# A change to a kernel

A Trainium2 kernel in raw Bass. Each change is traced through the code before it is run; then its result is given, and at the end why.

## The inputs

From the reference program:

~~~python
kernel_name = 'mk_adj_resnorm_d4_adj_r2_d7a6da'
~~~

The reference program's inputs, by name, type and shape:

~~~text
x: float32 [128, 64, 256]
adj: float32 [128, 64, 64]
nodemask: bool [128, 64]
L0_gnn_W_qkv: float32 [256, 1536]
L0_gnn_W_out: float32 [512, 256]
L0_gnn_b_out: float32 [256]
L1_gnn_W: float32 [256, 512]
L2_gnn_W1: float32 [512, 256]
L2_gnn_b1: float32 [512]
L2_gnn_gamma: float32 [512]
L2_gnn_beta: float32 [512]
L2_gnn_W2: float32 [256, 512]
L2_gnn_b2: float32 [256]
L3_gnn_Wqk: float32 [256, 256]
L3_gnn_bqk: float32 [256]
L3_gnn_Wl: float32 [256, 256]
L3_gnn_bl: float32 [256]
L3_gnn_Wr: float32 [256, 256]
L3_gnn_Wd: float32 [256, 1]
L3_gnn_bd: float32 [256]
~~~

## The kernel

This version passes the check below. Parts that the changes do not touch are left out, as marked.

~~~python
from contextlib import ExitStack
import concourse.bass as bass
from concourse import mybir
ALU = mybir.AluOpType
ACT = mybir.ActivationFunctionType
AX = mybir.AxisListType
F32 = mybir.dt.float32
F32R = mybir.dt.float32r
BF16 = mybir.dt.bfloat16
U8 = mybir.dt.uint8
P = 128
N = 64
D = 256
B = 128
H = 8
DH = 64
HID = 512
T = 4
GRP = B * N // (T * P)
TOK = T * P
C = D // P
HP = H // 2
HC = HID // P
NBIAS = HID + 3 * D
EPS_LN = 1e-5
# ... lines 26 to 50 stand in the diff
for _key, (_b, _c) in BANK.items():
    _prev = (_c - 1) % PER_BANK[_b]
    BEFORE[_key] = (_b, next(k for k, v in BANK.items() if v == (_b, _prev)), 1 if _c == 0 else 0)
# ... lines 54 to 60 left out
PER = {
# ... lines 62 to 70 left out
    "g_ready": 1, "meanT_ready": 1, "gT_ready": 1,
    "sum1_ready": 2, "stats1": 4, "mv1": 4, "var1": 2, "rstd1": 2, "x2_ready": 2,
# ... lines 73 to 79 stand in the diff
}
def graph_layers(nc, x, x_t, adj, adj_row0, mask_rows, wqkv, w_out, b_out, w_mean_t, w1_t, b1, gamma_c, beta_c, w2_t, b2,
                 wqk_t, bqk_c, wl_t, bl, wr_t, wd_r, bd_r, ident_c, ones3_c, mrow_c, out):
    with ExitStack() as ctx:
        def sb(name, shape, dt=F32):
            return ctx.enter_context(nc.sbuf_tensor(name, shape, dt))
        def split(name, shape):
            return [sb(name + "_hi", shape, F32R), sb(name + "_lo", shape, F32R)]
# ... lines 88 to 103 left out
        bias3 = sb("bias3", [96, NBIAS], BF16)
        bout = sb("bout", [P, D])
        wd = sb("wd", [P, D])
        bd = sb("bd", [P, D])
# ... lines 108 to 116 left out
        xTin = sb("xTin", [P, C, TOK])
        xT = split("xT", [P, C, TOK])
# ... lines 119 to 127 left out
        smax = sb("smax", [P, T, 2 * HP])
# ... lines 129 to 131 left out
        pT = sb("pT", [P, 2, HP, P])
        oT = split("oT", [P, HP, 2 * P])
        adjB = sb("adjB", [P, T, P])
        edge = sb("edge", [P, T, P], BF16)
        deg = sb("deg", [P, T])
# ... lines 137 to 139 left out
        meanT = sb("meanT", [P, T, P])
# ... lines 141 to 150 left out
        gT = sb("gT", [P, T, P])
# ... lines 152 to 155 left out
        agg3 = aggT
        spT = split("spT", [P, C, TOK])
        xgT = spT
# ... lines 159 to 166 stand in the diff
        simsum = sb("simsum", [P, T])
        simeps = sb("simeps", [P, T])
        simrec = sb("simrec", [P, T])
        xl = [sb(f"x{i + 1}", [P, T, D]) for i in range(3)]
# ... lines 171 to 177 left out
        def flat(ap):
            return ap.rearrange("p t n -> p (t n)")
# ... lines 180 to 185 left out
        biasrow = probf[0:1, HC * D:HC * D + HID + 2 * D]
        trow = flat(meanT[0:1, :, :])[:, 0:D]
        rem = [flat(gmat[0:1, :, :]), flat(gT[0:1, :, :])]
        bank = [ctx.enter_context(nc.psum_tensor(f"bank{i}", [P, 512], F32)) for i in range(8)]
        SEM = {n: ctx.enter_context(nc.semaphore(n)) for n in PER}
# ... lines 191 to 193 left out
        bias_in = ctx.enter_context(nc.semaphore("bias_in"))
        t_full = ctx.enter_context(nc.semaphore("t_full"))
        t_ready = ctx.enter_context(nc.semaphore("t_ready"))
        bias_ready = ctx.enter_context(nc.semaphore("bias_ready"))
# ... lines 198 to 202 left out
        def count(sem, g, k, back=0):
            n = g * PER[sem] + (k - back * PER[sem])
            return (zero_ready, 4) if isinstance(n, int) and n <= 0 else (SEM[sem], n)
        def apart(eng, g):
            if not isinstance(g, int):
                eng.sem_inc(parted, 1)
        def unit(k):
            return prob[:, k - k % 2:k - k % 2 + 2, :, k % 2, :]
        def rows_of(ap):
            return ap.rearrange("p t h n -> p (t h) n")
        def bank_of(fill, i):
            return bank[BANK[(fill, i)][0]]
        def filled(fill, i, g, back=0):
            b, c = BANK[(fill, i)]
            n = g * PER_BANK[b] + (c + 1 - back * PER_BANK[b])
            return (zero_ready, 4) if isinstance(n, int) and n <= 0 else (full[b], n)
        def emptied(fill, i, g):
            b, (f, j), back = BEFORE[(fill, i)]
            if f in ("s_even", "s_odd"):
                return count("shift_ready", g, 2 * j + 1 + (f == "s_odd"), back)
            return count(READ_OUT[f], g, j + 1, back)
# ... lines 224 to 239 stand in the diff
        adj_g = adj.rearrange("(g t h) n m -> g (h n) t m", t=T, h=2)
        adj_h = adj.rearrange("(g t h) n m -> g h n t m", t=T, h=2)
        mask_g = mask_rows.rearrange("a (g n) -> g a n", n=T * (P + N))
        block = ctx.enter_context(nc.Block())
        @block.sync
        def _(sp):
            sp.dma_start(mcst[:, :], mrow_c).then_inc(early_in, 16)
# ... lines 247 to 263 stand in the diff
                    sp.wait_ge(*count("meanA_ready", b, 1, 1))
                    sp.wait_ge(*count("sim_ready", b, 1, 1))
                    if isinstance(b, int) and b == 0:
                        sp.wait_ge(zero_ready, 1)
                    for h in range(2):
                        sp.dma_start(adjB[h * N:(h + 1) * N, :, h * N:(h + 1) * N],
                                     adj_h[b, h]).then_inc(SEM["adjB_in"], 16)
            def store(b):
# ... lines 272 to 278 stand in the diff
            for dst, src in ((raw_2, w2_t), (raw_o, w_out), (raw_m, w_mean_t), (raw_1, w1_t), (raw_qk, wqk_t),
                             (raw_lr[:, 0:C, :], wl_t), (raw_lr[:, C:2 * C, :], wr_t)):
# ... lines 281 to 291 stand in the diff
        @block.gpsimd
        def _(pool):
            pool.memset(adjB[:, :, :], 0.0).then_inc(zero_ready, 1)
            pool.memset(negh[:, :], -0.5).then_inc(zero_ready, 1)
# ... lines 296 to 323 stand in the diff
                                   ALU.add).then_inc(SEM["xb_ready"], 1)
            def inv_root(g, layer, name, lo, hi, k):
                pool.wait_ge(*count(f"mv{name}", g, hi))
                n = "_h" if layer == 4 else str(layer)
                apart(pool, g)
                pool.tensor_scalar(var[layer][:, lo:hi], mv[layer][:, lo:hi, 1], EPS_LN, None,
                                   ALU.add).then_inc(SEM[f"var{n}"], 1)
# ... lines 331 to 333 left out
            def graph_a(g, i):
                pool.wait_ge(*count("rdeg_ready", g, 1))
                pool.wait_ge(*count("adjB_in", g, 32))
                pool.wait_ge(*filled("meanT", 0, g, 1))
                pool.tensor_tensor(meanA[:, :, :], adjB[:, :, :],
                                   rdeg[:, :].rearrange("p (t a) -> p t a", a=1).broadcast_to([P, T, P]),
                                   ALU.mult).then_inc(SEM["meanA_ready"], 1)
            def graph_b(g, i):
                pool.wait_ge(*count("be_ready", g, 1))
                pool.wait_ge(*count("ht_ready", g, 1))
# ... lines 344 to 358 stand in the diff
                return ap.rearrange("(a n) -> a n", a=1).broadcast_to([n, ap.shape[0]])
            act.dma_start(gam[:, :], gamma_c).then_inc(bias_in, 16)
            act.dma_start(bet[:, :], beta_c).then_inc(bias_in, 16)
            act.dma_start(biasrow[:, 0:HID], row(b1, 1)).then_inc(bias_in, 16)
            act.dma_start(biasrow[:, HID:HID + D], row(b2, 1)).then_inc(bias_in, 16)
            act.dma_start(biasrow[:, HID + D:HID + 2 * D], row(bl, 1)).then_inc(bias_in, 16)
            act.dma_start(bout[:, :], row(b_out)).then_inc(bias_in, 16)
            act.dma_start(wd[:, :], row(wd_r)).then_inc(bias_in, 16)
            act.dma_start(bd[:, :], row(bd_r)).then_inc(bias_in, 16)
            def split(g, i):
                for c in range(C):
                    act.wait_ge(*count("xT_in", g, 32))
                    act.wait_ge(*filled("v", T - 1, g, 1))
                    act.activation(xT[0][:, c, :], xTin[:, c, :], ACT.Copy).then_inc(SEM["xT_hi"], 1)
            def copy_out(g, fill, i, dst, ready, func=ACT.Copy, **kw):
                act.wait_ge(*filled(fill, i, g))
                src = bank_of(fill, i)
                act.activation(dst, src[:, :], func, **kw).then_inc(SEM[ready], 1)
            def mixmat(g, i):
                act.wait_ge(*count("adjA_in", g, 16))
                act.activation(expA[:, :, :], adjA[:, :, :], ACT.Exp, scale=-1.0).then_inc(SEM["expA_ready"], 1)
            def val(g, i):
                act.wait_ge(*filled("v", i, g))
                src = bank_of("v", i)[:, :].rearrange("n (p e d) -> n e p d", e=2, d=DH)
                for gr in range(2):
# ... lines 384 to 394 stand in the diff
                ins = act.activation(oT[0][:, :, (i % 2) * P:(i % 2 + 1) * P],
                                     src[:, :].rearrange("p (a n) -> p a n", a=HP), ACT.Copy)
                ins.then_inc(SEM["oT_hi"], 1)
            def graph_a(g, i):
                act.wait_ge(*filled("ht", 0, g))
                src = bank_of("ht", 0)
                ins = act.activation(flat(hT0[:, :, :]), src[:, 0:T * P // 2].bitcast(BF16), ACT.Copy)
                ins.then_inc(SEM["ht_ready"], 1)
            def up(g, i):
                copy_out(g, "up", i, r[:, i, :], "relu_ready", ACT.Relu)
# ... lines 405 to 424 stand in the diff
                "turn3": lambda g, i: copy_out(g, "turn3", i, xgT[0][:, i, :], "turn3_hi"),
# ... lines 426 to 432 stand in the diff
            def setup(ins):
                done[0] += 1
# ... lines 435 to 440 left out
            def split_weight(pair, src):
                setup(dve.tensor_copy(pair[0][:, :, :], src))
                dve.tensor_tensor(pair[1][:, :, :], src, pair[0][:, :, :].bitcast(F32),
                                  ALU.subtract).then_inc(weights_ready, 1)
            dve.wait_ge(qkv_in, 16 * 3 * C)
# ... lines 446 to 448 left out
            def other_weights():
                dve.wait_ge(weights_in, 16 * 9)
                dve.wait_ge(bias_in, 16 * 8)
                dve.wait_ge(t_full, 1)
                dve.tensor_copy(trow, bank[7][0:1, 0:D]).then_inc(t_ready, 1)
# ... lines 454 to 460 left out
            def wide(ap, n):
                return ap.rearrange("p (t a) -> p t a", a=1).broadcast_to([ap.shape[0], ap.shape[1], n])
            def low_part(g, fill, i, lo, hi, name):
# ... lines 464 to 467 left out
                dve.tensor_tensor(lo, src, hi.bitcast(F32), ALU.subtract).then_inc(SEM[f"{name}_lo"], 1)
            def low_chunk(pair, fill, name):
                return lambda g, i: low_part(g, fill, i, pair[1][:, i, :], pair[0][:, i, :], name)
# ... lines 471 to 485 stand in the diff
                for t in range(lo, hi):
                    dve.wait_ge(*count(f"stats{n}", g, t + 1))
                    apart(dve, g)
                    dve.bn_aggr(mv[layer][:, t, :], stats[layer][:, t, :]).then_inc(SEM[f"mv{n}"], 1)
            def scale(g, layer, src, dst, lo, hi, ready, k):
                n = "_h" if layer == 4 else str(layer)
                dve.wait_ge(*count(f"rstd{n}", g, k + 1))
                for t in range(lo, hi):
# ... lines 494 to 500 stand in the diff
                                         .broadcast_to([4, T, P]), op0=ALU.max, op1=ALU.mult)\
# ... lines 502 to 507 stand in the diff
                ins.then_inc(SEM["mm_ready"], 1)
                dve.wait_ge(*count("expA_ready", g, 1))
                dve.wait_ge(*count("adjA_in", g, 16))
                dve.tensor_tensor(mix[:, :, :], expA[:, :, :], adjA[:, :, :], ALU.add).then_inc(SEM["mix_sum"], 1)
                dve.wait_ge(*count("mm_ready", g, 1))
# ... lines 513 to 530 stand in the diff
                dve.tensor_reduce(ssum[:, k, :], rows_of(u), AX.X, ALU.add).then_inc(SEM["sum_ready"], 1)
                dve.wait_ge(*count("sum_ready", g, k + 1))
                dve.tensor_scalar(ssc[:, k, :], ssum[:, k, :], 1.0 / MIX, None, ALU.mult).then_inc(SEM["rsum_ready"], 1)
                dve.wait_ge(*count("rsum_ready", g, 2 * k + 1))
                dve.reciprocal(srec[:, k, :], ssc[:, k, :]).then_inc(SEM["rsum_ready"], 1)
                dve.wait_ge(*count("rsum_ready", g, 2 * k + 2))
                dve.tensor_tensor(rows_of(u), rows_of(u), wide(srec[:, k, :], N), ALU.mult)\
                   .then_inc(SEM["prob_ready"], 1)
                dve.wait_ge(*count("prob_ready", g, k + 1))
                dve.wait_ge(*count("mix_ready", g, 1))
                t = k - k % 2
                dve.tensor_tensor(u, u, mix[:, t:t + 2, :].rearrange("p t (a n) -> p t a n", a=1)
                                  .broadcast_to([P, 2, HP, N]), ALU.add).then_inc(SEM["attn_ready"], 1)
            def out0(g, i):
                lo, hi = 2 * i, 2 * i + 2
                dve.wait_ge(*filled("out0", i, g))
                src = bank_of("out0", i)
                dve.wait_ge(*count("xb_ready", g, 1))
# ... lines 549 to 555 stand in the diff
                dve.tensor_scalar(edge[:, :, :], adjB[:, :, :], 0.0, None, ALU.not_equal).then_inc(SEM["edge_ready"], 1)
                dve.tensor_reduce(deg[:, :], adjB[:, :, :], AX.X, ALU.add).then_inc(SEM["deg_ready"], 1)
                dve.wait_ge(*count("deg_ready", g, 1))
                dve.tensor_scalar(degm[:, :], deg[:, :], 1e-6, None, ALU.max).then_inc(SEM["degmax"], 1)
                dve.wait_ge(*count("degmax", g, 1))
                dve.reciprocal(rdeg[:, :], degm[:, :]).then_inc(SEM["rdeg_ready"], 1)
            def graph_b(g, i):
                dve.wait_ge(*filled("cnt", 0, g))
# ... lines 564 to 576 left out
                dve.tensor_tensor(dn[:, :], drec[:, :], dpos[:, :], ALU.mult).then_inc(SEM["dn_ready"], 1)
            def graph_c(g, i):
                dve.wait_ge(*filled("sym", 0, g))
# ... lines 580 to 584 left out
            def mean(g, i):
                lo, hi = 2 * i, 2 * i + 2
                dve.wait_ge(*filled("mean", i, g))
                src = bank_of("mean", i)
                dve.wait_ge(*count("x1_ready", g, 2))
                dve.wait_ge(*count("out_done", g, 32, 1))
                ins = dve.scalar_tensor_tensor(out=flat(xl[1][:, lo:hi, :]), in0=src[:, :], scalar=0.0,
# ... lines 592 to 604 stand in the diff
                    scale(g, 4, r, r, i, i + 1, "h_ready", i)
            def qk(g, i):
                dve.wait_ge(*count("qk_tanh", g, i + 1))
                dve.tensor_scalar(qkT[0][:, i, :], qkraw[:, i, :], 1.0, None, ALU.add).then_inc(SEM["qk_hi"], 1)
                dve.wait_ge(*count("qk_hi", g, i + 1))
                dve.scalar_tensor_tensor(out=qkT[1][:, i, :], in0=qkraw[:, i, :], scalar=1.0,
                                         in1=qkT[0][:, i, :].bitcast(F32), op0=ALU.add,
                                         op1=ALU.subtract).then_inc(SEM["qk_lo"], 1)
            def hyper(g, i):
                lo, hi = 2 * i, 2 * i + 2
                dve.wait_ge(*filled("hyper", i, g))
                src = bank_of("hyper", i)
                dve.wait_ge(*count("x2_ready", g, 2))
                ins = dve.scalar_tensor_tensor(out=flat(xl[2][:, lo:hi, :]), in0=flat(xl[1][:, lo:hi, :]), scalar=2.0,
# ... lines 619 to 632 stand in the diff
                                                 in0=flat(gate[:, 2 * k:2 * k + 2, :]), scalar=1.0,
                                                 in1=flat(xl[2][:, 2 * k:2 * k + 2, :]),
                                                 op0=ALU.add, op1=ALU.mult).then_inc(SEM["xg_ready"], 1)
            def simi(g, i):
                dve.wait_ge(*filled("sim", 0, g))
# ... lines 638 to 642 left out
                dve.tensor_reduce(simsum[:, :], sim[:, :, :], AX.X, ALU.add).then_inc(SEM["simsum"], 1)
                dve.wait_ge(*count("simsum", g, 1))
                dve.tensor_scalar(simeps[:, :], simsum[:, :], 64e-6, None, ALU.add).then_inc(SEM["simeps"], 1)
# ... lines 646 to 648 left out
                dve.tensor_tensor(smat[:, :, :], sim[:, :, :], wide(simrec[:, :], P), ALU.mult).then_inc(SEM["s_ready"], 1)
            def out3(g, i):
                lo, hi = 2 * i, 2 * i + 2
                dve.wait_ge(*filled("out3", i, g))
                src = bank_of("out3", i)
                ins = dve.scalar_tensor_tensor(out=flat(xl[3][:, lo:hi, :]), in0=src[:, :], scalar=0.0,
# ... lines 655 to 673 stand in the diff
            pe.wait_ge(weights_in, 16 * 9)
            pe.wait_ge(bias_in, 16 * 8)
            for c in range(HC):
# ... lines 677 to 691 left out
            def mixmat(g, i):
                pe.wait_ge(*count("mask_rows", g, 2))
                pe.wait_ge(*emptied("mixmat", 0, g))
                dst = bank_of("mixmat", 0)
                apart(pe, g)
                for t in range(T):
                    ins = pe.matmul(dst[:, t * N:(t + 1) * N], mi[:, t, :], mj[:, t, :],
                                    start=True, stop=True)
                now_full(ins, "mixmat", 0)
            def proj(name, w, g, i):
                pe.wait_ge(*count("xT_lo", g, 2))
# ... lines 703 to 705 left out
            def val(g, i):
                pe.wait_ge(*emptied("v", i, g))
                dst = bank_of("v", i)
                now_full(product(dst[:, :], [(tile_of(xT, c, i), chunk(wv, c)) for c in range(C)]), "v", i)
            def score(g, i):
                if isinstance(g, int) and g == 0 and i == 0:
                    pe.wait_ge(weights_ready, 9)
                    pe.wait_ge(bias_ready, 18)
                pe.wait_ge(*count("q_ready", g, HP))
                pe.wait_ge(*count("k_ready", g, HP))
                pe.wait_ge(*emptied("s_odd", i, g))
                dst = [bank_of("s_even", i), bank_of("s_odd", i)]
                apart(pe, g)
                for e in range(2):
                    for k in range(2):
                        pe.matmul(dst[e][:, k * HP * N:(k + 1) * HP * N], mi[:, 2 * i + k, :],
                                  mj[:, 2 * i + k:2 * i + k + 1, :].broadcast_to([4, HP, N]),
                                  start=(k == 0), stop=False, skip_group_check=True)
                ins = None
                for k in range(2):
                    for p in range(HP):
                        for gr in range(2):
                            for e in range(2):
                                tok = slice((2 * i + k) * P + gr * N, (2 * i + k) * P + (gr + 1) * N)
                                col = (k * HP + p) * N
                                ins0, ins = ins, pe.matmul(dst[e][gr * N:(gr + 1) * N, col:col + N],
                                                qT[e * DH:(e + 1) * DH, p, tok], kT[e * DH:(e + 1) * DH, p, tok],
                                                start=False, stop=(k == 1 and p == HP - 1), skip_group_check=True)
                now_full(ins0, "s_even", i)
                now_full(ins, "s_odd", i)
            def turnp(g, i):
# ... lines 737 to 743 left out
            def pv(g, i):
# ... lines 745 to 762 left out
            def out0(g, i):
                pe.wait_ge(*count("oT_lo", g, 2 * i + 2))
                pe.wait_ge(*emptied("out0", i, g))
                two_tiles("out0", i, lambda t: [(tile_of(oT, p, t % 2), chunk(wo, p)) for p in range(HP)])
            def turned(name, g, i, src, ready, n):
                pe.wait_ge(*count(ready, g, n))
# ... lines 769 to 773 left out
            def graph_a(g, i):
                pe.wait_ge(*count("edge_ready", g, 1))
                pe.wait_ge(*emptied("ht", 0, g))
# ... lines 777 to 780 left out
            def graph_b(g, i):
                pe.wait_ge(*count("ht_ready", g, 1))
                pe.wait_ge(*emptied("cnt", 0, g))
# ... lines 784 to 790 left out
            def graph_c(g, i):
                pe.wait_ge(*count("bht_ready", g, 1))
                pe.wait_ge(*emptied("sym", 0, g))
                dst = bank_of("sym", 0)
# ... lines 795 to 800 stand in the diff
                for t in range(T):
                    ins = pe.transpose(dst[:, t * P:(t + 1) * P], meanA[:, t, :], ident[:, :])
                now_full(ins, "meanT", 0)
            def graph_d(g, i):
                pe.wait_ge(*count("g_ready", g, 1))
                pe.wait_ge(*emptied("gT", 0, g))
# ... lines 807 to 817 left out
            def agg(g, i):
                pe.wait_ge(*count("meanT_ready", g, 1))
                gathered("agg", g, i, xl[0], meanT)
            def mean(g, i):
                pe.wait_ge(*count("turn1_lo", g, 2))
                pe.wait_ge(*count("agg_lo", g, 2))
                two_tiles("mean", i, lambda t: [(tile_of(x1T, c, t), chunk(wm, c)) for c in range(C)]
                          + [(tile_of(aggT, c, t), chunk(wm, C + c)) for c in range(C)])
            def spread(g, i):
                pe.wait_ge(*count("x2_ready", g, 2))
                pe.wait_ge(*count("gT_ready", g, 1))
                gathered("spread", g, i, xl[1], gT)
            def up(g, i):
# ... lines 831 to 833 left out
                now_full(product(dst[:, :], [(tile_of(spT, c, i), chunk(w1, c)) for c in range(C)], (0, HID)), "up", i)
            def down(g, i):
                pe.wait_ge(*count("hT_lo", g, HC))
                pe.wait_ge(*emptied("down", i, g))
                two_tiles("down", i, lambda t: [(tile_of(hT, c, t), chunk(w2, c)) for c in range(HC)],
                          (HID + 2 * D, NBIAS))
            def hyper(g, i):
# ... lines 841 to 848 left out
            def qk(g, i):
                pe.wait_ge(*count("turn3_lo", g, 2))
# ... lines 851 to 853 left out
            def simi(g, i):
                pe.wait_ge(*count("qk_lo", g, 2))
                pe.wait_ge(*emptied("sim", 0, g))
# ... lines 857 to 860 left out
            def turn_s(g, i):
                pe.wait_ge(*count("s_ready", g, 1))
                pe.wait_ge(*emptied("turn_s", 0, g))
# ... lines 864 to 870 left out
            def out3(g, i):
                pe.wait_ge(*count("agg3_lo", g, 2))
                pe.wait_ge(*emptied("out3", i, g))
                two_tiles("out3", i, lambda t: [(tile_of(agg3, c, t), chunk(wlr, c)) for c in range(C)]
                          + [(tile_of(xgT, c, t), chunk(wlr, C + c)) for c in range(C)], (HID + D, HID + 2 * D))
            steps = {
# ... lines 877 to 890 stand in the diff
    from concourse import mybir as _mybir
    from concourse.bass_utils import run_bass_kernel_spmd as _run
    a = {k: _np.asarray(v) for k, v in inputs.items()}
# ... lines 894 to 916 left out
    for name, arr in arrays.items():
        arr = _np.ascontiguousarray(arr)
        maps[f"in_{name}"] = arr
        args.append(nc.dram_tensor(f"in_{name}", arr.shape, _mybir.dt.from_np(arr.dtype), kind="ExternalInput").ap())
# ... lines 921 to 924 left out
~~~

## The check

Each version is built for the chip and then run in the instruction-level simulator with its race detector on. The run must end, and the outputs must be finite and agree with the reference within bounds. A version can fail by a data race, a semaphore race, a deadlock, NaN or inf, wrong values, a read of memory that it has not written, or a refusal by the build. The simulator fills memory that was never written with NaN and refuses most reads of bytes that still belong to an earlier tile.

## Change 1, to the kernel above

~~~diff
--- before.py
+++ after.py
@@ -26,25 +26,36 @@
 MIX = 0.33
 BIG = 2.0 ** 120
 SCHEDULE = [
-    ("A", "split", 0), ("A", "mixmat", 0), ("A", "q", 0), ("B", "graph_a", 0), ("B", "turn1", 0), ("B", "turn1", 1),
-    ("A", "q", 1), ("B", "graph_b", 0), ("A", "q", 2), ("B", "graph_c", 0), ("A", "q", 3), ("B", "agg", 0),
-    ("B", "agg", 1), ("B", "graph_d", 0), ("A", "k", 0), ("B", "mean", 0), ("B", "mean", 1),
-    ("A", "k", 1), ("A", "k", 2), ("A", "k", 3), ("B", "spread", 0), ("B", "spread", 1), ("A", "v", 0),
-    ("B", "up", 0), ("B", "up", 1), ("A", "v", 1), ("B", "up", 2), ("B", "up", 3), ("A", "v", 2), ("A", "v", 3),
-    ("A", "score", 0), ("B", "turn_h", 0), ("B", "turn_h", 1), ("B", "turn_h", 2), ("B", "turn_h", 3),
-    ("A", "score", 1), ("B", "down", 0), ("B", "down", 1), ("B", "hyper", 0), ("B", "hyper", 1),
-    ("A", "turnp", 0), ("A", "turnp", 1), ("A", "pv", 0), ("A", "pv", 1), ("A", "turnp", 2), ("A", "turnp", 3),
+    ("B", "turn1", 0), ("B", "turn1", 1), ("A", "q", 2), ("A", "q", 3), ("B", "graph_a", 0), ("A", "mask", 0),
+    ("A", "k", 0), ("B", "graph_b", 0), ("A", "mixmat", 0), ("B", "graph_m", 0), ("A", "k", 1),
+    ("B", "graph_c", 0), ("B", "agg", 0), ("B", "agg", 1), ("B", "graph_d", 0), ("A", "k", 2),
+    ("B", "mean", 0), ("B", "mean", 1), ("A", "k", 3), ("A", "v", 0), ("A", "v", 1),
+    ("B", "spread", 0), ("B", "spread", 1), ("A", "score", 0), ("A", "shift", 0), ("A", "shift", 1),
+    ("B", "up", 0), ("B", "up", 1), ("A", "soft", 0), ("A", "v", 2), ("B", "up", 2), ("A", "soft", 1), ("B", "up", 3),
+    ("A", "v", 3), ("A", "score", 1), ("A", "shift", 2), ("A", "shift", 3),
+    ("B", "turn_h", 0), ("B", "turn_h", 1), ("B", "turn_h", 2), ("B", "turn_h", 3), ("B", "gate", 0),
+    ("N", "split", 0), ("A", "turnp", 0), ("A", "turnp", 1), ("B", "down", 0), ("A", "soft", 2), ("B", "down", 1),
+    ("A", "soft", 3), ("A", "pv", 0), ("B", "hyper", 0), ("B", "hyper", 1), ("A", "pv", 1),
+    ("N", "split_low", 0), ("A", "turnp", 2), ("A", "turnp", 3),
     ("A", "out0", 0), ("B", "turn3", 0), ("B", "turn3", 1), ("A", "pv", 2), ("B", "qk", 0), ("B", "qk", 1),
-    ("A", "pv", 3), ("B", "sim", 0), ("A", "out0", 1), ("B", "turn_s", 0), ("B", "agg3", 0), ("B", "agg3", 1),
-    ("B", "out3", 0), ("B", "out3", 1),
+    ("A", "pv", 3), ("B", "sim", 0), ("A", "out0", 1), ("B", "turn_s", 0), ("N", "q", 0), ("B", "agg3", 0),
+    ("B", "agg3", 1), ("N", "q", 1), ("B", "out3", 0), ("B", "out3", 1),
 ]
-FILLS = {"mixmat": ["mixmat"], "graph_a": ["ht"], "graph_b": ["cnt"], "graph_c": ["sym", "meanT"], "graph_d": ["gT"],
-         "score": ["s_even", "s_odd"], "turnp": ["pT"], "pv": ["oT"], "split": []}
+FILLS = {"graph_a": ["ht"], "graph_b": ["cnt"], "graph_c": ["sym"], "graph_m": ["meanT"], "graph_d": ["gT"],
+         "score": ["s_even", "s_odd"], "turnp": ["pT"], "pv": ["oT"],
+         "split": [], "split_low": [], "mask": [], "shift": [], "soft": [], "gate": []}
 BANK = {}
 PER_BANK = [0] * 8
+_turn = {True: 0, False: 4}
+_order = []
 for _s, _n, _i in SCHEDULE:
     for _f in FILLS.get(_n, [_n]):
-        _k = sum(1 for (f, i), (b, c) in BANK.items() if (b < 4) == (_s == "A")) % 4 + (0 if _s == "A" else 4)
+        _order.append((_turn[_s != "B"], _s == "N", _f, _i))
+        _turn[_s != "B"] = (_turn[_s != "B"] + 1) % 4 + (4 if _s == "B" else 0)
+for _k in range(8):
+    _here = [x for x in _order if x[0] == _k]
+    assert [x[1] for x in _here] == sorted(x[1] for x in _here)
+    for _, _, _f, _i in sorted(_here, key=lambda x: not x[1]):
         BANK[(_f, _i)] = (_k, PER_BANK[_k])
         PER_BANK[_k] += 1
 BEFORE = {}
@@ -73,7 +84,7 @@
     "spread_hi": 2, "spread_lo": 2, "relu_ready": 4, "stats_h": 4, "mv_h": 4, "var_h": 4, "rstd_h": 4, "h_ready": 4,
     "hT_hi": 4, "hT_lo": 4, "down_ready": 2,
     "sum2_ready": 2, "stats2": 4, "mv2": 4, "var2": 2, "rstd2": 2, "x3_ready": 2,
-    "z_ready": 4, "gate_ready": 2, "xg_ready": 2, "turn3_hi": 2, "turn3_lo": 2, "qk_tanh": 2, "qk_hi": 2,
+    "z_ready": 2, "gate_ready": 2, "xg_ready": 2, "turn3_hi": 2, "turn3_lo": 2, "qk_tanh": 2, "qk_hi": 2,
     "qk_lo": 2,
     "sim_ready": 1, "simsum": 1, "simeps": 1, "simrec": 1, "s_ready": 1, "sT_ready": 1, "agg3_hi": 2, "agg3_lo": 2,
     "sum3_ready": 2, "stats3": 4, "mv3": 4, "var3": 2, "rstd3": 2, "x4_ready": 2,
@@ -159,8 +170,8 @@
         r = sb("r", [P, T, HID])
         qkraw = r[:, 0:C, :]
         yw = sb("yw", [P, T, D])
-        gate = yw
-        xg = gate
+        gate = r[:, C:2 * C, :].rearrange("p a (b d) -> p (a b) d", d=D)
+        xg = yw
         sim = hT0
         smat = sim
         sT = bhT
@@ -224,16 +235,18 @@
         def now_full(ins, fill, i):
             ins.then_inc(full[BANK[(fill, i)][0]], 1)
         def rounds(eng, body):
-            body(0, None)
-            body(1, 0)
-            with eng.Fori(1, GRP - 1) as g:
-                body(g + 1, g)
-            body(None, GRP - 1)
-        def run(steps, a, b):
+            body(0, None, None)
+            body(1, 0, None)
+            body(2, 1, 0)
+            with eng.Fori(1, GRP - 2) as g:
+                body(g + 2, g + 1, g)
+            body(None, GRP - 1, GRP - 2)
+            body(None, None, GRP - 1)
+        def run(steps, n, a, b):
+            group = {"N": n, "A": a, "B": b}
             for stream, name, i in SCHEDULE:
-                g = a if stream == "A" else b
-                if g is not None and name in steps:
-                    steps[name](g, i)
+                if group[stream] is not None and name in steps:
+                    steps[name](group[stream], i)
         x_g = x.rearrange("(g t h) n d -> g (h n) t d", t=T, h=2)
         out_g = out.rearrange("(g t h) n d -> g (h n) t d", t=T, h=2)
         xT_g = x_t.rearrange("(c p) (g n) -> g p c n", p=P, n=TOK)
@@ -247,17 +260,17 @@
             sp.dma_start(ident[:, :], ident_c).then_inc(early_in, 16)
             sp.dma_start(onesf[:, :], ones3_c).then_inc(early_in, 16)
             wqkv_v = wqkv.rearrange("(c k) (h i d) -> i c k h d", k=P, h=H, i=3)
-            def load(a, b):
+            def load(n, a, b):
+                if n is not None:
+                    sp.wait_ge(*count("xT_lo", n, 2, 1))
+                    for c in range(C):
+                        sp.dma_start(xTin[:, c, :], xT_g[n][:, c, :]).then_inc(SEM["xT_in"], 16)
                 if a is not None:
                     sp.wait_ge(*count("mask_rows", a, 2, 1))
                     apart(sp, a)
                     sp.dma_start(masks[:, :], mask_g[a]).then_inc(SEM["mask_in"], 16)
-                    sp.wait_ge(*count("xT_lo", a, 2, 1))
-                    for c in range(C):
-                        sp.dma_start(xTin[:, c, :], xT_g[a][:, c, :]).then_inc(SEM["xT_in"], 16)
                     sp.wait_ge(*count("mix_sum", a, 1, 1))
                     sp.dma_start(adjA[:, :, :], adj_g[a]).then_inc(SEM["adjA_in"], 16)
-                if a is not None:
                     sp.wait_ge(*count("sum0_ready", a, 2, 1))
                     sp.dma_start(xin[:, :, :], x_g[a]).then_inc(SEM["x_in"], 16)
                 if b is not None:
@@ -272,7 +285,7 @@
                 for i in range(2):
                     sp.wait_ge(*count("x4_ready", b, i + 1))
                     sp.dma_start(out_g[b][:, 2 * i:2 * i + 2, :], xl[3][:, 2 * i:2 * i + 2, :]).then_inc(SEM["out_done"], 16)
-            load(0, None)
+            load(0, None, None)
             for i, w in enumerate((raw_q, raw_k, raw_v)):
                 for c in range(C):
                     sp.dma_start(w[:, c, :].rearrange("p (h d) -> p h d", h=H), wqkv_v[i, c]).then_inc(qkv_in, 16)
@@ -281,11 +294,14 @@
                 sp.dma_start(dst, src.rearrange("(c k) n -> k c n", k=P)).then_inc(weights_in, 16)
             sp.dma_start(bqk[:, :], bqk_c).then_inc(weights_in, 16)
             sp.dma_start(row0[:, :], adj_row0).then_inc(weights_in, 16)
-            load(1, 0)
-            with sp.Fori(1, GRP - 1) as g:
-                load(g + 1, g)
+            load(1, 0, None)
+            load(2, 1, 0)
+            with sp.Fori(1, GRP - 2) as g:
+                load(g + 2, g + 1, g)
                 store(g - 1)
-            load(None, GRP - 1)
+            load(None, GRP - 1, GRP - 2)
+            store(GRP - 3)
+            load(None, None, GRP - 1)
             store(GRP - 2)
             store(GRP - 1)
             sp.wait_ge(*count("out_done", GRP - 1, 32))
@@ -296,28 +312,32 @@
             pool.memset(bias3[:, :], 0.0).then_inc(zero_ready, 1)
             pool.memset(onescol[:, :], 1.0).then_inc(zero_ready, 1)
             pool.wait_ge(zero_ready, 4)
-            split_steps = 0
-            for src, lo, n in ((biasrow[:, 0:HID], 0, HID), (biasrow[:, HID:HID + 2 * D], HID, 2 * D),
-                               (trow, HID + 2 * D, D)):
+            split_steps = [0]
+            def bias_parts(src, lo, n):
                 at = slice(lo, lo + n)
-                pool.wait_ge(bias_in, 16 * 8)
-                if lo == HID + 2 * D:
+                first, second = rem[0][:, 0:n], rem[1][:, 0:n]
+                before = split_steps[0]
+                split_steps[0] += 6
+                pool.tensor_copy(bias3[0:1, at], src).then_inc(bias_ready, 1)
+                pool.wait_ge(bias_ready, before + 1)
+                pool.tensor_tensor(first, src, bias3[0:1, at], ALU.subtract).then_inc(bias_ready, 1)
+                pool.wait_ge(bias_ready, before + 2)
+                pool.tensor_copy(bias3[32:33, at], first).then_inc(bias_ready, 1)
+                pool.wait_ge(bias_ready, before + 3)
+                pool.tensor_copy(second, bias3[32:33, at]).then_inc(bias_ready, 1)
+                pool.wait_ge(bias_ready, before + 4)
+                pool.tensor_tensor(second, first, second, ALU.subtract).then_inc(bias_ready, 1)
+                pool.wait_ge(bias_ready, before + 5)
+                pool.tensor_copy(bias3[64:65, at], second).then_inc(bias_ready, 1)
+                pool.wait_ge(bias_ready, before + 6)
+            pool.wait_ge(bias_in, 16 * 8)
+            bias_parts(biasrow[:, 0:HID], 0, HID)
+            bias_parts(biasrow[:, HID:HID + 2 * D], HID, 2 * D)
+            def keys(g, i):
+                if isinstance(g, int) and g == 0 and i == 0:
                     pool.wait_ge(t_ready, 1)
-                pool.tensor_copy(bias3[0:1, at], src).then_inc(bias_ready, 1)
-                pool.wait_ge(bias_ready, split_steps + 1)
-                pool.tensor_tensor(rem[0][:, 0:n], src, bias3[0:1, at], ALU.subtract).then_inc(bias_ready, 1)
-                pool.wait_ge(bias_ready, split_steps + 2)
-                pool.tensor_copy(bias3[32:33, at], rem[0][:, 0:n]).then_inc(bias_ready, 1)
-                pool.wait_ge(bias_ready, split_steps + 3)
-                pool.tensor_copy(rem[1][:, 0:n], bias3[32:33, at]).then_inc(bias_ready, 1)
-                pool.wait_ge(bias_ready, split_steps + 4)
-                pool.tensor_tensor(rem[1][:, 0:n], rem[0][:, 0:n], rem[1][:, 0:n],
-                                   ALU.subtract).then_inc(bias_ready, 1)
-                pool.wait_ge(bias_ready, split_steps + 5)
-                pool.tensor_copy(bias3[64:65, at], rem[1][:, 0:n]).then_inc(bias_ready, 1)
-                split_steps += 6
-                pool.wait_ge(bias_ready, split_steps)
-            def mixmat(g, i):
+                    bias_parts(trow, HID + 2 * D, D)
+            def residual(g, i):
                 pool.wait_ge(*count("x_in", g, 16))
                 pool.tensor_tensor(xin[:, :, :], xin[:, :, :],
                                    bout[:, :].rearrange("p (a d) -> p a d", a=1).broadcast_to([P, T, D]),
@@ -344,15 +364,29 @@
                 pool.tensor_tensor(bhT[:, :, :], hT0[:, :, :],
                                    be[:, :].rearrange("p (t a) -> p t a", a=1).broadcast_to([P, T, P]),
                                    ALU.mult).then_inc(SEM["bht_ready"], 1)
+            def gate_argument(g, i):
+                pool.wait_ge(*filled("turn_h", HC - 1, g))
+                pool.tensor_tensor(gate[:, :, :], wd[:, :].rearrange("p (a d) -> p a d", a=1).broadcast_to([P, T, D]),
+                                   deg[:, :].rearrange("p (t a) -> p t a", a=1).broadcast_to([P, T, D]),
+                                   ALU.mult).then_inc(SEM["z_ready"], 1)
+                pool.wait_ge(*count("z_ready", g, 1))
+                pool.tensor_tensor(gate[:, :, :], gate[:, :, :],
+                                   bd[:, :].rearrange("p (a d) -> p a d", a=1).broadcast_to([P, T, D]),
+                                   ALU.add).then_inc(SEM["z_ready"], 1)
+            def split_low(g, i):
+                for c in range(C):
+                    pool.wait_ge(*count("xT_hi", g, c + 1))
+                    pool.tensor_tensor(xT[1][:, c, :], xTin[:, c, :], xT[0][:, c, :].bitcast(F32),
+                                       ALU.subtract).then_inc(SEM["xT_lo"], 1)
             steps = {
-                "mixmat": mixmat, "graph_a": graph_a, "graph_b": graph_b,
+                "mask": residual, "k": keys, "graph_a": graph_a, "graph_b": graph_b, "gate": gate_argument, "split_low": split_low,
                 "out0": lambda g, i: inv_root(g, 0, "0", 2 * i, 2 * i + 2, i),
                 "mean": lambda g, i: inv_root(g, 1, "1", 2 * i, 2 * i + 2, i),
                 "hyper": lambda g, i: inv_root(g, 2, "2", 2 * i, 2 * i + 2, i),
                 "out3": lambda g, i: inv_root(g, 3, "3", 2 * i, 2 * i + 2, i),
                 "up": lambda g, i: inv_root(g, 4, "_h", i, i + 1, i),
             }
-            rounds(pool, lambda a, b: run(steps, a, b))
+            rounds(pool, lambda n, a, b: run(steps, n, a, b))
         @block.scalar
         def _(act):
             def row(ap, n=P):
@@ -384,11 +418,10 @@
                     for e in range(2):
                         ins = act.activation(v[e * N:(e + 1) * N, i, gr, :, :], src[gr * N:(gr + 1) * N, e], ACT.Copy)
                 ins.then_inc(SEM["v_ready"], 1)
-            def score(g, i):
-                for k in range(2 * i, 2 * i + 2):
-                    act.wait_ge(*count("shift_ready", g, k + 1))
-                    act.activation(rows_of(unit(k)), rows_of(unit(k)), ACT.Exp,
-                                   scale=float(DH) ** -0.5).then_inc(SEM["exp_ready"], 1)
+            def shift(g, k):
+                act.wait_ge(*count("shift_ready", g, k + 1))
+                act.activation(rows_of(unit(k)), rows_of(unit(k)), ACT.Exp,
+                               scale=float(DH) ** -0.5).then_inc(SEM["exp_ready"], 1)
             def pv(g, i):
                 act.wait_ge(*filled("oT", i, g))
                 src = bank_of("oT", i)
@@ -405,20 +438,20 @@
             def down(g, i):
                 copy_out(g, "down", i, flat(yw[:, 2 * i:2 * i + 2, :]), "down_ready")
             def hyper(g, i):
-                act.wait_ge(*count("z_ready", g, 2 * i + 2))
+                act.wait_ge(*count("z_ready", g, 2))
                 act.activation(gate[:, 2 * i:2 * i + 2, :], gate[:, 2 * i:2 * i + 2, :], ACT.Tanh,
                                scale=0.5).then_inc(SEM["gate_ready"], 1)
             def qk(g, i):
                 copy_out(g, "qk", i, qkraw[:, i, :], "qk_tanh", ACT.Tanh, scale=0.25, bias=bqk[:, i:i + 1])
             steps = {
-                "split": split, "mixmat": mixmat, "v": val, "score": score, "pv": pv, "graph_a": graph_a, "up": up,
+                "split": split, "mixmat": mixmat, "v": val, "shift": shift, "pv": pv, "graph_a": graph_a, "up": up,
                 "down": down, "hyper": hyper, "qk": qk,
                 "q": lambda g, i: copy_out(g, "q", i, qT[:, i, :], "q_ready"),
                 "k": lambda g, i: copy_out(g, "k", i, kT[:, i, :], "k_ready"),
                 "turnp": lambda g, i: copy_out(g, "pT", i, pT[:, i % 2].rearrange("p a n -> p (a n)"), "pT_ready"),
                 "turn1": lambda g, i: copy_out(g, "turn1", i, x1T[0][:, i, :], "turn1_hi"),
                 "agg": lambda g, i: copy_out(g, "agg", i, aggT[0][:, i, :], "agg_hi"),
-                "graph_c": lambda g, i: copy_out(g, "meanT", 0, flat(meanT[:, :, :]), "meanT_ready"),
+                "graph_m": lambda g, i: copy_out(g, "meanT", 0, flat(meanT[:, :, :]), "meanT_ready"),
                 "graph_d": lambda g, i: copy_out(g, "gT", 0, flat(gT[:, :, :]), "gT_ready"),
                 "spread": lambda g, i: copy_out(g, "spread", i, spT[0][:, i, :], "spread_hi"),
                 "turn_h": lambda g, i: copy_out(g, "turn_h", i, hT[0][:, i, :], "hT_hi"),
@@ -426,7 +459,7 @@
                 "turn_s": lambda g, i: copy_out(g, "turn_s", 0, flat(sT[:, :, :]), "sT_ready"),
                 "agg3": lambda g, i: copy_out(g, "agg3", i, agg3[0][:, i, :], "agg3_hi"),
             }
-            rounds(act, lambda a, b: run(steps, a, b))
+            rounds(act, lambda n, a, b: run(steps, n, a, b))
         @block.vector
         def _(dve):
             done = [0]
@@ -471,15 +504,10 @@
             def pv(g, i):
                 at = slice((i % 2) * P, (i % 2 + 1) * P)
                 low_part(g, "oT", i, oT[1][:, :, at], oT[0][:, :, at], "oT")
-            def split(g, i):
-                for c in range(C):
-                    dve.wait_ge(*count("xT_hi", g, c + 1))
-                    dve.tensor_tensor(xT[1][:, c, :], xTin[:, c, :], xT[0][:, c, :].bitcast(F32),
-                                      ALU.subtract).then_inc(SEM["xT_lo"], 1)
-            def val(g, i):
+            def keys(g, i):
                 if isinstance(g, int) and g == 0 and i == 0:
                     other_weights()
-            def norm(g, layer, name, src, dst, lo, hi, ready):
+            def norm(g, layer, src, lo, hi):
                 n = "_h" if layer == 4 else str(layer)
                 for t in range(lo, hi):
                     dve.bn_stats(stats[layer][:, t, :], src[:, t, :]).then_inc(SEM[f"stats{n}"], 1)
@@ -494,7 +522,7 @@
                     ins = dve.tensor_scalar(dst[:, t, :], src[:, t, :], mv[layer][:, t, 0:1],
                                             rstd[layer][:, t:t + 1], ALU.subtract, ALU.mult)
                 ins.then_inc(SEM[ready], 1)
-            def mixmat(g, i):
+            def mask(g, i):
                 dve.wait_ge(*count("mask_in", g, 16))
                 dve.scalar_tensor_tensor(out=mi[:, :, :], in0=masks[:, 0:T * P].rearrange("p (t n) -> p t n", n=P),
                                          scalar=mcst[:, 0:1], in1=mcst[:, 1:1 + P].rearrange("p (a n) -> p a n", a=1)
@@ -502,6 +530,7 @@
                    .then_inc(SEM["mask_rows"], 1)
                 dve.tensor_scalar(flat(mj[:, :, :]), masks[:, T * P:T * (P + N)], mcst[:, 0:1], None,
                                   ALU.max).then_inc(SEM["mask_rows"], 1)
+            def mixmat(g, i):
                 dve.wait_ge(*filled("mixmat", 0, g))
                 src = bank_of("mixmat", 0)
                 ins = dve.tensor_scalar(flat(mm01[:, :, :]), src[:, 0:T * N], 1.0 / BIG, 1.0, ALU.mult, ALU.add)
@@ -513,18 +542,14 @@
                 dve.wait_ge(*count("mix_sum", g, 1))
                 dve.scalar_tensor_tensor(out=mix[:, :, :], in0=mix[:, :, :], scalar=MIX, in1=mm01[:, :, :],
                                          op0=ALU.mult, op1=ALU.mult).then_inc(SEM["mix_ready"], 1)
-            def score(g, i):
-                for k in range(2 * i, 2 * i + 2):
-                    dve.wait_ge(*filled("s_odd" if k % 2 else "s_even", i, g))
-                    src = bank_of("s_odd" if k % 2 else "s_even", i)[:, :].rearrange("p (h n) -> p h n", n=N)
-                    dve.tensor_reduce(smax[:, k, :], src, AX.X, ALU.max).then_inc(SEM["max_ready"], 1)
-                    dve.wait_ge(*count("max_ready", g, k + 1))
-                    dve.tensor_tensor(rows_of(unit(k)), src, wide(smax[:, k, :], N),
-                                      ALU.subtract).then_inc(SEM["shift_ready"], 1)
-                    if k > 0:
-                        soft(g, k - 1)
-                    if k == T - 1:
-                        soft(g, k)
+            def shift(g, k):
+                fill = "s_odd" if k % 2 else "s_even"
+                dve.wait_ge(*filled(fill, k // 2, g))
+                src = bank_of(fill, k // 2)[:, :].rearrange("p (h n) -> p h n", n=N)
+                dve.tensor_reduce(smax[:, k, :], src, AX.X, ALU.max).then_inc(SEM["max_ready"], 1)
+                dve.wait_ge(*count("max_ready", g, k + 1))
+                dve.tensor_tensor(rows_of(unit(k)), src, wide(smax[:, k, :], N),
+                                  ALU.subtract).then_inc(SEM["shift_ready"], 1)
             def soft(g, k):
                 u = unit(k)
                 dve.wait_ge(*count("exp_ready", g, k + 1))
@@ -549,7 +574,7 @@
                 ins = dve.tensor_tensor(flat(xl[0][:, lo:hi, :]), src[:, :], flat(xin[:, lo:hi, :]), ALU.add)
                 ins.then_inc(SEM["sum0_ready"], 1)
                 dve.wait_ge(*count("sum0_ready", g, i + 1))
-                norm(g, 0, "0", xl[0], xl[0], lo, hi, "x1_ready")
+                norm(g, 0, xl[0], lo, hi)
                 scale(g, 0, xl[0], xl[0], lo, hi, "x1_ready", i)
             def graph_a(g, i):
                 dve.wait_ge(*count("adjB_in", g, 32))
@@ -592,13 +617,13 @@
                                                in1=flat(xl[0][:, lo:hi, :]), op0=ALU.max, op1=ALU.add)
                 ins.then_inc(SEM["sum1_ready"], 1)
                 dve.wait_ge(*count("sum1_ready", g, i + 1))
-                norm(g, 1, "1", xl[1], xl[1], lo, hi, "x2_ready")
+                norm(g, 1, xl[1], lo, hi)
                 if i == 1:
                     scale(g, 1, xl[1], xl[1], 0, 2, "x2_ready", 0)
                     scale(g, 1, xl[1], xl[1], 2, 4, "x2_ready", 1)
             def up(g, i):
                 dve.wait_ge(*count("relu_ready", g, i + 1))
-                norm(g, 4, "_h", r, r, i, i + 1, "h_ready")
+                norm(g, 4, r, i, i + 1)
                 if i > 0:
                     scale(g, 4, r, r, i - 1, i, "h_ready", i - 1)
                 if i == T - 1:
@@ -619,14 +644,10 @@
                                                in1=src[:, :], op0=ALU.mult, op1=ALU.add)
                 ins.then_inc(SEM["sum2_ready"], 1)
                 dve.wait_ge(*count("sum2_ready", g, i + 1))
-                norm(g, 2, "2", xl[2], xl[2], lo, hi, "x3_ready")
+                norm(g, 2, xl[2], lo, hi)
                 if i == 1:
-                    for t in range(T):
-                        dve.scalar_tensor_tensor(out=gate[:, t, :], in0=wd[:, :], scalar=deg[:, t:t + 1],
-                                                 in1=bd[:, :], op0=ALU.mult, op1=ALU.add).then_inc(SEM["z_ready"], 1)
                     for k in range(2):
                         scale(g, 2, xl[2], xl[2], 2 * k, 2 * k + 2, "x3_ready", k)
-                    for k in range(2):
                         dve.wait_ge(*count("x3_ready", g, k + 1))
                         dve.wait_ge(*count("gate_ready", g, k + 1))
                         dve.scalar_tensor_tensor(out=flat(xg[:, 2 * k:2 * k + 2, :]),
@@ -655,19 +676,19 @@
                                                in1=flat(xl[2][:, lo:hi, :]), op0=ALU.max, op1=ALU.add)
                 ins.then_inc(SEM["sum3_ready"], 1)
                 dve.wait_ge(*count("sum3_ready", g, i + 1))
-                norm(g, 3, "3", xl[3], xl[3], lo, hi, "x4_ready")
+                norm(g, 3, xl[3], lo, hi)
                 if i == 1:
                     scale(g, 3, xl[3], xl[3], 0, 2, "x4_ready", 0)
                     scale(g, 3, xl[3], xl[3], 2, 4, "x4_ready", 1)
             steps = {
-                "split": split, "mixmat": mixmat, "v": val, "score": score, "pv": pv, "out0": out0,
+                "mask": mask, "mixmat": mixmat, "k": keys, "shift": shift, "soft": soft, "pv": pv, "out0": out0,
                 "graph_a": graph_a, "graph_b": graph_b, "graph_c": graph_c, "mean": mean, "up": up, "hyper": hyper,
                 "qk": qk, "sim": simi, "out3": out3,
                 "turn1": low_chunk(x1T, "turn1", "turn1"), "agg": low_chunk(aggT, "agg", "agg"),
                 "spread": low_chunk(spT, "spread", "spread"), "turn_h": low_chunk(hT, "turn_h", "hT"),
                 "turn3": low_chunk(xgT, "turn3", "turn3"), "agg3": low_chunk(agg3, "agg3", "agg3"),
             }
-            rounds(dve, lambda a, b: run(steps, a, b))
+            rounds(dve, lambda n, a, b: run(steps, n, a, b))
         @block.tensor
         def _(pe):
             pe.wait_ge(setup_dve, 2)
@@ -795,6 +816,7 @@
                 for t in range(T):
                     ins = pe.matmul(dst[:, t * P:(t + 1) * P], hT0[:, t, :], bhT[:, t, :], start=True, stop=True)
                 now_full(ins, "sym", 0)
+            def graph_m(g, i):
                 pe.wait_ge(*count("meanA_ready", g, 1))
                 pe.wait_ge(*emptied("meanT", 0, g))
                 dst = bank_of("meanT", 0)
@@ -877,14 +899,14 @@
                 "mixmat": mixmat, "q": lambda g, i: proj("q", wq, g, i), "k": lambda g, i: proj("k", wk, g, i),
                 "v": val, "score": score, "turnp": turnp, "pv": pv, "out0": out0,
                 "turn1": lambda g, i: turned("turn1", g, i, xl[0], "x1_ready", 2),
-                "graph_a": graph_a, "graph_b": graph_b, "graph_c": graph_c, "graph_d": graph_d, "agg": agg,
+                "graph_a": graph_a, "graph_b": graph_b, "graph_m": graph_m, "graph_c": graph_c, "graph_d": graph_d, "agg": agg,
                 "mean": mean, "spread": spread, "up": up,
                 "turn_h": lambda g, i: turned("turn_h", g, i, r, "h_ready", T),
                 "down": down, "hyper": hyper,
                 "turn3": lambda g, i: turned("turn3", g, i, xg, "xg_ready", 2),
                 "qk": qk, "sim": simi, "turn_s": turn_s, "agg3": agg3_, "out3": out3,
             }
-            rounds(pe, lambda a, b: run(steps, a, b))
+            rounds(pe, lambda n, a, b: run(steps, n, a, b))
 def kernel(**inputs):
     import numpy as _np
     import concourse.bacc as _bacc
~~~

### Trace

1. Hunks in order.
 - SCHEDULE gains a stream "N" (group n = a+1). FILLS splits graph_m, shift, soft, gate and split_low out of older steps. BANK is built from `_order`, with N fills numbered first.
 - `"z_ready": 4` becomes 2.
 - `gate` moves from `yw` to `r[:, C:2 * C, :]`, and `xg` becomes `yw`.
 - `rounds`/`run` take three groups. SP's `load` and `store` calls are re-cut.
 - Pool: `bias_parts`, `keys` (third bias split), `residual`, `gate_argument`, `split_low`.
 - ACT: `shift`, graph_m, z_ready wait of 2.
 - DVE: `keys`, `mask`, `mixmat`, `shift`, `soft`; `norm` loses arguments; z and the xT low part leave DVE.
 - PE: graph_m is split from graph_c.

2. Banks 0-3, run by hand.
 - Order: q2→0, q3→1, k0→2, mixmat→3, k1→0, k2→1, k3→2, v0→3, v1→0, s_even0→1, s_odd0→2, v2→3, v3→0, s_even1→1, s_odd1→2, pT0→3, pT1→0, oT0→1, oT1→2, pT2→3, pT3→0, out0_0→1, oT2→2, oT3→3, out0_1→0, N q0→1, N q1→2.
 - Bank 1 is [q0, q3, k2, s_even0, s_even1, oT0, out0_0]. Bank 2 is [q1, k0, k3, s_odd0, s_odd1, oT1, oT2].
 - In both banks N comes after all A fills, so the assert holds. Counting N first is right: q0 of group a+1 has count (a+1)·7+0, directly after out0_0 of group a at a·7+6. `back` = 1 then names out0_0 of the earlier group, its true predecessor.

3. Does PE's score, which waits only `emptied("s_odd", i, g)`, leave s_even unguarded in the new banks? For i=0, s_odd follows k3 and s_even follows k2; `count("k_ready", g, HP)` covers both. For i=1 the wait is shift_ready 2, and DVE issues shift 0 before shift 1 on a strict FIFO queue, so shift_ready 1 is included. Covered.

4. Banks 4-7: turn1 4,5; ht 6; cnt 7; meanT 4; sym 5; agg 6,7; gT 4; mean 5,6; spread 7,4; up 5,6,7,4; turn_h 5,6,7,4; down 5,6; hyper 7,4; turn3 5,6; qk 7,4; sim 5; turn_s 6; agg3 7,4; out3 5,6. PE issues them in this order, with meanT keeping its own `emptied("meanT", 0, g)`. Consistent.

5. Rounds. GRP is 16. Bodies are (0,-,-), (1,0,-), (2,1,0); the loop g=1..13 gives n 3..15, a 2..14, b 1..13; then (-,15,14), (-,-,15). Every group is visited once per stream. Stores are 0..12 in the loop, then `GRP - 3` = 13, 14, 15. Complete.

6. xT hand-over. May ACT overwrite xT for group 1 while PE still needs group 0? `filled("v", T - 1, g, 1)` at g=1 gives 7+4-7 = 4 on bank 0, which is v3 of group 0, the last reader of xT. Pool writes `xT[1]` only after `xT_hi`, hence after the same wait. SP refills xTin after `count("xT_lo", n, 2, 1)`; Pool's reads end there, and ACT's read precedes xT_hi. The projection waits `xT_lo` 2. Ordered.

7. qT is now written for n while a is in flight. N q0 comes after both score steps on PE; ACT's copy waits q's fill, and the Trainium skill's TensorE page says matmuls complete in program order, so score has finished reading. q_ready still counts q0, q1, q2, q3 per group.

8. gate in r.
 - Pool waits `filled("turn_h", HC - 1, g)`. All transposes of r precede that increment, and PE had waited for all h_ready.
 - The second Pool op reads what the first wrote and waits z_ready 1. ACT waits z_ready 2, matching the new PER. DVE waits gate_ready k+1 before reading.
 - qkraw is r[:, 0:2] and gate r[:, 2:4], so ACT's qk writes are disjoint.
 - The next group's relu overwrites gate only after PE's up, which follows turn3's wait on xg_ready 2. The view merges (a b) with strides 512 and 256, a legal regrouping: 2×512 = 4×256.

9. xg = yw. Could DVE overwrite yw while PE's hyper reads it? The xg op is under `i == 1`, after `filled("hyper", i, g)` with i=1, so both hyper fills are done. ACT's next down write waits a fill issued after turn3 and agg3, the readers of xg. No overlap.

10. Removed DVE z code also read deg, wd and bd. Pool already waited `bias_in` 16·8 for wd and bd, and rdeg_ready (after deg) in graph_a. DVE rewrites deg only in the next graph_a, which follows its gate_ready wait, which follows z_ready 2. Operands are SBUF only, legal for GpSimd.

11. Bias setup. Three `bias_parts` calls give 18 increments, the value PE's score waits for. `trow` lives in meanT, and `rem` in gmat and gT; the third call runs in round 1, when B is None, so no graph step writes those yet. DVE's `other_weights` now runs at k 0 of group 0, also round 1, and increments t_ready. Bank 7, read for trow, has no B fill before round 2. Biasrow lies in prob; shift 0 waits score's fill, which waits bias_ready 18. The staging lines are left out, yet k 0 comes no later in the A stream than the old v 0 with respect to v, score and prob.

12. Is there a waiting cycle in round 2?
 - DVE: shift 0, shift 1, up 0, up 1, soft 0, up 2, soft 1, up 3, shift 2, shift 3. ACT: shift 0, shift 1, up 0, up 1, v 2, up 2, up 3, v 3, shift 2, shift 3. Each exp precedes the soft that needs it.
 - Pool's up-3 inverse root precedes gate, and h_ready needs only that.
 - turnp's wait is left out. If it wanted all four attn_ready, DVE would still reach soft 2 and soft 3 without PE's turnp, since shift 2 and 3 precede it on ACT. ACT's hyper needs z_ready, already issued.
 - SP's loads at round start wait on results of the previous round only. Nothing cycles.

13. mask moved before mixmat. DVE rewrites mi and mj after the previous group's shift 3, which waits s_odd's fill, later than every read of them. PE's mixmat waits mask_rows 2. The expA rewrite follows adjA_in, which SP issues after mix_sum. Sound.

14. `norm(g, layer, src, lo, hi)`: the printed body uses only those names, and all five calls match. turn1 reads x1_ready 2 from the previous round, and out0 rewrites xl[0] after agg and mean of b. graph_m's earlier meanT write waits its fill, after the prior agg on PE.

15. Weighing. No printed line leaves an access unordered. The riskiest new access is Pool's write of gate into r, closed by `pool.wait_ge(*filled("turn_h", HC - 1, g))` and, for the next group, by turn3's xg_ready wait. Remaining doubt lies in left-out staging aliases and in Pool writing an F32R operand, a combination the Trainium skill does not rule on. The forecast is that the version passes.

Verdict before the run: it passes the check (chance of passing: 83 in 100).

### Result

The version passed the check.

## Why change 1 passed

A near version deadlocked:

~~~text
DeadlockException: Deadlock detected!
simulate(): machine quiescent with 25 timeline(s) still parked — deadlock:
  core 0 I-1199: parked on SemWait { wait: SyncWait { sync_type: semaphore, id: 104, ant_name: Some("mask_in"), wait_mode: sem_ge_imm, wait_value: Some(16), wait_reg: None }, receive_overhead_ns: 7 }
  core 0 I-233: parked on SemWait { wait: SyncWait { sync_type: semaphore, id: 210, ant_name: Some("t_ready"), wait_mode: sem_ge_imm, wait_value: Some(1), wait_reg: None }, receive_overhead_ns: 35 }
[cut]
~~~

From that version to this one:

~~~diff
--- before.py
+++ after.py
@@ -313,25 +313,29 @@
             pool.memset(onescol[:, :], 1.0).then_inc(zero_ready, 1)
             pool.wait_ge(zero_ready, 4)
-            split_steps = 0
-            for src, lo, n in ((biasrow[:, 0:HID], 0, HID), (biasrow[:, HID:HID + 2 * D], HID, 2 * D),
-                               (trow, HID + 2 * D, D)):
+            split_steps = [0]
+            def bias_parts(src, lo, n):
                 at = slice(lo, lo + n)
-                pool.wait_ge(bias_in, 16 * 8)
-                if lo == HID + 2 * D:
+                first, second = rem[0][:, 0:n], rem[1][:, 0:n]
+                before = split_steps[0]
+                split_steps[0] += 6
+                pool.tensor_copy(bias3[0:1, at], src).then_inc(bias_ready, 1)
+                pool.wait_ge(bias_ready, before + 1)
+                pool.tensor_tensor(first, src, bias3[0:1, at], ALU.subtract).then_inc(bias_ready, 1)
+                pool.wait_ge(bias_ready, before + 2)
+                pool.tensor_copy(bias3[32:33, at], first).then_inc(bias_ready, 1)
+                pool.wait_ge(bias_ready, before + 3)
+                pool.tensor_copy(second, bias3[32:33, at]).then_inc(bias_ready, 1)
+                pool.wait_ge(bias_ready, before + 4)
+                pool.tensor_tensor(second, first, second, ALU.subtract).then_inc(bias_ready, 1)
+                pool.wait_ge(bias_ready, before + 5)
+                pool.tensor_copy(bias3[64:65, at], second).then_inc(bias_ready, 1)
+                pool.wait_ge(bias_ready, before + 6)
+            pool.wait_ge(bias_in, 16 * 8)
+            bias_parts(biasrow[:, 0:HID], 0, HID)
+            bias_parts(biasrow[:, HID:HID + 2 * D], HID, 2 * D)
+            def keys(g, i):
+                if isinstance(g, int) and g == 0 and i == 0:
                     pool.wait_ge(t_ready, 1)
-                pool.tensor_copy(bias3[0:1, at], src).then_inc(bias_ready, 1)
-                pool.wait_ge(bias_ready, split_steps + 1)
-                pool.tensor_tensor(rem[0][:, 0:n], src, bias3[0:1, at], ALU.subtract).then_inc(bias_ready, 1)
-                pool.wait_ge(bias_ready, split_steps + 2)
-                pool.tensor_copy(bias3[32:33, at], rem[0][:, 0:n]).then_inc(bias_ready, 1)
-                pool.wait_ge(bias_ready, split_steps + 3)
-                pool.tensor_copy(rem[1][:, 0:n], bias3[32:33, at]).then_inc(bias_ready, 1)
-                pool.wait_ge(bias_ready, split_steps + 4)
-                pool.tensor_tensor(rem[1][:, 0:n], rem[0][:, 0:n], rem[1][:, 0:n],
-                                   ALU.subtract).then_inc(bias_ready, 1)
-                pool.wait_ge(bias_ready, split_steps + 5)
-                pool.tensor_copy(bias3[64:65, at], rem[1][:, 0:n]).then_inc(bias_ready, 1)
-                split_steps += 6
-                pool.wait_ge(bias_ready, split_steps)
+                    bias_parts(trow, HID + 2 * D, D)
             def residual(g, i):
                 pool.wait_ge(*count("x_in", g, 16))
@@ -376,5 +380,5 @@
                                        ALU.subtract).then_inc(SEM["xT_lo"], 1)
             steps = {
-                "mask": residual, "graph_a": graph_a, "graph_b": graph_b, "gate": gate_argument, "split_low": split_low,
+                "mask": residual, "k": keys, "graph_a": graph_a, "graph_b": graph_b, "gate": gate_argument, "split_low": split_low,
                 "out0": lambda g, i: inv_root(g, 0, "0", 2 * i, 2 * i + 2, i),
                 "mean": lambda g, i: inv_root(g, 1, "1", 2 * i, 2 * i + 2, i),
~~~

The easiest break is start-up. Pool's third bias split waits `t_ready`, which DVE raises only in `other_weights()`, now called from `keys` at `("A", "k", 0)`, behind `("A", "mask", 0)`.

In the near version that wait stood in Pool's setup, ahead of `rounds`. The message shows both ends: I-233 parked on `t_ready` 1, I-1199 on `mask_in` 16. The only printed waits on those two semaphores are Pool's setup wait and the one in DVE's `mask`. The rest of the chain is in the code. SP's `load(1, 0, None)` first does `sp.wait_ge(*count("xT_lo", n, 2, 1))`, which is 2 for n=1, and only then issues the mask DMA. `xT_lo` now comes from Pool's `split_low`, which could not start while Pool sat in setup. So the cycle was Pool, DVE, SP, Pool.

The line that keeps it right is `"k": keys` in Pool's steps, with the `t_ready` wait inside `keys`. `split_low` of group 0 runs in `body(0, None, None)`, so SP gets `xT_lo` 2 and loads the mask. DVE then passes `mask` and raises `t_ready`, and Pool's wait in `body(1, 0, None)` ends.

The deciding rule comes from the code: a wait in an engine's setup holds back every later step of that engine.

On a chip. No chip run of this version is shown, and a pass in the simulator leaves that open.

The trace in hindsight. The forecast was right. Step 11 comes nearest: it places the third `bias_parts` call and `other_weights` in round 1, but uses that only for buffer and bank occupancy. Step 12 looks for a cycle "in round 2" alone; its clause "SP's loads at round start wait on results of the previous round only" holds, including `xT_lo` 2 for `load(1, 0, None)`. The chain `mask_in`, `xT_lo`, `split_low`, `t_ready` at start-up was never walked, so the riskiest place was missed and step 15 named the gate write instead. The recounted banks, 16 groups, 18 bias increments and stores agree with the code. 

Step 11's staging and step 12's `turnp` wait rested on left-out lines. For this check the pass settles both, and step 15's Pool write into F32R.

To carry over. When work that feeds a load moves to another engine, and a setup producer moves into a round, walk the first rounds: any wait in that engine's setup must be met without a step the engine itself runs later.
